# A change to a kernel

A Trainium2 kernel in raw Bass. Each change is traced through the code before it is run; then its result is given, and at the end why.

## The inputs

From the reference program:

~~~python
kernel_name = 'mk_adaln_d1_jaxref_r8_d071d9'
_drawn_inputs = setup_inputs
def setup_inputs(seed: int=0):
    np.random.seed(seed)
    _w = jnp.asarray
    def _L0_attn_setup():
        import jax, jax.numpy as jnp
        import numpy as np
        BLOCK_H = 32
        BLOCK_W = 32
        N_FEAT = 512
        K_FEAT = 512
        key = jax.random.key(seed)
        k1, k2, k3 = jax.random.split(key, 3)
        data = jax.random.normal(k1, (4, 128, K_FEAT), dtype=jnp.float32)
        weight = jax.random.normal(k2, (N_FEAT, K_FEAT), dtype=jnp.float32) * 0.02
        nb, kb = (N_FEAT // BLOCK_H, K_FEAT // BLOCK_W)
        block_pattern = jax.random.randint(k3, (nb, kb), 0, 2, dtype=jnp.int32)
        mask = jnp.repeat(jnp.repeat(block_pattern, BLOCK_H, axis=0), BLOCK_W, axis=1)
        return {'data': data, 'weight': weight, 'mask': mask}
    _L0_attn_in = _L0_attn_setup()
    def _L0_ffn_setup():
        import jax, jax.numpy as jnp
        import numpy as np
        HIDDEN = 512
        INTER = 1376
        SPARSITY = 0.5
        def _ternary_weight(key, out_dim, in_dim, sparsity):
            k_mask, k_sign = jax.random.split(key)
            nonzero = jax.random.bernoulli(k_mask, 1.0 - sparsity, (out_dim, in_dim))
            sign = jnp.where(jax.random.bernoulli(k_sign, 0.5, (out_dim, in_dim)), 1.0, -1.0)
            return (nonzero * sign).astype(jnp.float32)
        key = jax.random.key(seed)
        kx, kg, ku, kd, ksg, ksu, ksd = jax.random.split(key, 7)
        x = jax.random.normal(kx, (4, 256, HIDDEN), dtype=jnp.float32)
        Wg = _ternary_weight(kg, INTER, HIDDEN, SPARSITY)
        Wu = _ternary_weight(ku, INTER, HIDDEN, SPARSITY)
        Wd = _ternary_weight(kd, HIDDEN, INTER, SPARSITY)
        ag = jax.random.uniform(ksg, (INTER,), dtype=jnp.float32, minval=0.5, maxval=1.5) / np.sqrt(HIDDEN)
        au = jax.random.uniform(ksu, (INTER,), dtype=jnp.float32, minval=0.5, maxval=1.5) / np.sqrt(HIDDEN)
        ad = jax.random.uniform(ksd, (HIDDEN,), dtype=jnp.float32, minval=0.5, maxval=1.5) / np.sqrt(INTER)
        return {'x': x, 'Wg': Wg, 'Wu': Wu, 'Wd': Wd, 'ag': ag, 'au': au, 'ad': ad}
    _L0_ffn_in = _L0_ffn_setup()
    _L0_c = _w((lambda *s: np.random.randn(*s).astype(np.float32) * 0.05)(2, 512))
    _L0_wmod = _w((lambda *s: np.random.randn(*s).astype(np.float32) * 0.05)(512, 6 * 512) * 512 ** (-0.5))
    _d = {'L0_attn_data': _L0_attn_in['data'], 'L0_attn_weight': _L0_attn_in['weight'], 'L0_attn_mask': _L0_attn_in['mask'], 'L0_ffn_Wg': _L0_ffn_in['Wg'], 'L0_ffn_Wu': _L0_ffn_in['Wu'], 'L0_ffn_Wd': _L0_ffn_in['Wd'], 'L0_ffn_ag': _L0_ffn_in['ag'], 'L0_ffn_au': _L0_ffn_in['au'], 'L0_ffn_ad': _L0_ffn_in['ad'], 'L0_c': _L0_c, 'L0_wmod': _L0_wmod}
    _x0 = _d['L0_attn_data']
    _d['L0_attn_data'] = jax.random.normal(jax.random.fold_in(jax.random.key(seed), 1), (2, 512, 512), dtype=_x0.dtype)
    del _x0
    return _d
def setup_inputs(seed=0):
    import zlib
    import numpy as np
    out = dict(_drawn_inputs(seed))
    spreads = {}
    factors = {'L0_ffn_ag': 3.044, 'L0_ffn_au': 3.55, 'L0_ffn_ad': 3.581}
    for name, (base, spread) in spreads.items():
        noise = np.random.default_rng([zlib.crc32(name.encode()), seed]).standard_normal(out[name].shape)
        drawn = base * np.exp(spread * noise) if base else spread * noise
        out[name] = jnp.asarray(drawn.astype(out[name].dtype))
    for name, factor in factors.items():
        out[name] = (out[name] * factor).astype(out[name].dtype)
    return out
~~~

## The kernel

This version passes the check below. Parts that the changes do not touch are left out, as marked.

~~~python
from contextlib import ExitStack
import concourse.bass as bass
from concourse import mybir
F32 = mybir.dt.float32
F32R = mybir.dt.float32r
I32 = mybir.dt.int32
U16 = mybir.dt.uint16
U8 = mybir.dt.uint8
ALU = mybir.AluOpType
ACT = mybir.ActivationFunctionType
AX_X = mybir.AxisListType.X
AX_XY = mybir.AxisListType.XY
AX_C = mybir.AxisListType.C
P = 128
D = 512
KT = D // P
NB = 2
TT = 4
SEQ = TT * P
F = 1376
C = -(-F // P)
FT = F - (C - 1) * P
BLK = 32
NBLK = D // BLK
EPS = 1e-5
GATE_MIN = 0.25
STEPS = NB * C
WARM_UP = 17
BY_POOL = TT
SETS = 4
SET_OF = [0, 1, 1, 2]
GATE_AT = 2 * KT
BLK_BANK = [7, 6, 7, 6]
MOST = 3 * KT
H1_CHUNK = C + -NB * KT * SEQ // (3 * D)
TURN_CHUNK = H1_CHUNK - 4
GRP = P // BLK
XN_FIRST = 2 * TT
MOVES = [(i, j) for i in range(P // BLK) for j in range(P // BLK) if i != j]
BY_SYNC = 7
LAG = 2
FIRST_ALONE = [0, 3]
HELD = 4
HALF = D // 2
SHIFT = BLK + NB
CHECKS_AT = {0: 1, 1: 1, 2: 1, 3: 1, 4: 1, 5: 1}
FLAG_VECTOR_AT = {1: 1, 6: 2}
GROUPS = [(0, 3), (3, C - HELD), (C - HELD, C)]
GROUP_OF = [g for g, (a, b) in enumerate(GROUPS) for _ in range(a, b)]
def gu_bank(s, u):
    return 3 if (s, u) == (1, 1) else (2 * s + u + 2) % 3
def adaln_block(nc, x, att_w, att_mask, cond, mod_ln1, mod_ln2, mod_gate, w_gu, w_gu_tail, w_down,
                scales, scales_tail, down_scale, out):
    with ExitStack() as ctx:
        def sb(name, shape, dt=F32):
            return ctx.enter_context(nc.sbuf_tensor(name, shape, dt))
        def sem(name):
            return ctx.enter_context(nc.semaphore(name))
        xt = sb("xt", [P, NB * TT, D])
        xn = sb("xn", [P, TT, D])
# ... lines 61 to 65 left out
        modw = sb("modw", [P, 3, KT, D])
        rows = sb("rows", [P, 3, P])
        wffn = sb("wffn", [P, C, 3 * D])
# ... lines 69 to 85 left out
        gate_line = nc.dram_tensor("gate_line", (2, NB, KT, P), F32, kind="Internal").ap()
# ... lines 87 to 96 left out
        mv = sb("mv", [P, 2 * NB, TT, 2])
        veps = sb("veps", [P, 2 * NB, TT])
        rstd = sb("rstd", [P, 2 * NB, TT])
        mhalf = sb("mhalf", [P, TT])
        chk = sb("chk", [P, C])
        flagv = sb("flagv", [P, len(GROUPS)])
        flagm = sb("flagm", [1, len(GROUPS)])
        flags = sb("flags", [1, len(GROUPS)], I32)
        gates = maskt[:, :, :].bitcast(F32)
        early = wffn[:, TURN_CHUNK:H1_CHUNK, :].rearrange("p c n -> p (c n)")
        xq0 = early[:, 0:TT * D].rearrange("p (j n) -> p j n", n=TT * P)
        xb0 = early[:, TT * D:2 * TT * D].rearrange("p (i n) -> p i n", n=D)
        xturn = early[:, 2 * TT * D:3 * TT * D].rearrange("p (k s) -> p k s", s=SEQ)
        xq = modw[:, 0, :, :].rearrange("p t (j k c) -> p t j k c", j=P // BLK, k=KT)
        xb = modw[:, 1, :, :].rearrange("p t (i k c) -> p t i k c", i=P // BLK, k=KT)
        h1 = wffn[:, H1_CHUNK:C, :].rearrange("p c n -> p (c n)")[:, 0:NB * KT * SEQ]\
            .rearrange("p (b k t) -> p b k t", b=NB, k=KT)
        silu_g = awork[:, 0:2, :]
        inner = awork[:, 2:4, :]
        def raw_gu(c, u, k):
            return wffn[:, c, (u * KT + k) * P:(u * KT + k + 1) * P]
        def raw_d(c):
            return wffn[:, c, 2 * D:3 * D]
        def whi_d(s):
            return ht[:, 0, 1, 0, :] if s == STEPS - 1 else whi_dn[:, s % 3, :]
        def inner_part(s, part):
            return ht[:, 0, 0, part, :] if s == STEPS - 1 else in_split[:, s % 3, part, :]
        bank = [ctx.enter_context(nc.psum_tensor(f"bank{i}", [P, D], F32)) for i in range(8)]
# ... lines 125 to 135 left out
        tail_zero = sem("tail_zero")
# ... lines 137 to 140 left out
        rows_done = sem("rows_done")
# ... lines 142 to 165 left out
        msum_ok = sem("msum_ok")
        blk_done = sem("blk_done")
        keep_ok = sem("keep_ok")
        masked = sem("masked")
        bn_done = sem("bn_done")
        stats_ok = sem("stats_ok")
        veps_ok = sem("veps_ok")
        rstd_ok = sem("rstd_ok")
        xn_ok = sem("xn_ok")
        xt_done = sem("xt_done")
        h_first = sem("h_first")
        h_ok = sem("h_ok")
        h_hi = sem("h_hi")
        h_lo = sem("h_lo")
        att_done = sem("att_done")
        att_read = sem("att_read")
        x1_ok = sem("x1_ok")
        d_blocks = [sem(f"d_blocks{j}") for j in range(P // BLK)]
        kept_ok = sem("kept_ok")
        d_turn = [sem(f"d_turn{j}") for j in range(GRP)]
        checked = sem("checked")
        flagv_ok = sem("flagv_ok")
        flag_max = sem("flag_max")
        flag_ok = sem("flag_ok")
        wgu_hi = sem("wgu_hi")
        wd_hi = sem("wd_hi")
        gate_mm = sem("gate_mm")
        up_mm = sem("up_mm")
        silu_ok = sem("silu_ok")
        inner_ok = sem("inner_ok")
# ... lines 196 to 203 left out
        half_read = sem("half_read")
        def wait_down(eng, s):
            if s % C == C - 1:
                eng.wait_ge(acc_mm, TT * (s // C + 1))
            else:
                eng.wait_ge(down_mm, s - s // C + 1)
        def move_first(eng, n):
            i, j = MOVES[n]
            eng.dma_start(xb0[BLK * j:BLK * (j + 1), i, :], xq0[BLK * i:BLK * (i + 1), j, :])\
               .then_inc(d_turn[j], 16)
        def store_first_gate(eng):
            eng.wait_ge(gturn_ok, 1)
            line = gate_line[0].rearrange("b k i -> (b k) i")
            for g in range(GRP):
                eng.dma_start(line[:, g * BLK:(g + 1) * BLK], gturn[BLK * g:BLK * g + NB * KT, :])\
                   .then_inc(d_line[0], 16)
        def store_second_gate(eng):
            eng.wait_ge(gline_ok, 1)
            line = gate_line[1].rearrange("b k i -> (b k i)").rearrange("(n c) -> n c", c=BLK)
            eng.dma_start(line, gline[0:BLK, :]).then_inc(d_line[1], 16)
        block = ctx.enter_context(nc.Block())
        @block.sync
        def _(sp):
            for t in range(TT):
                sp.dma_start(xt[:, t, :], x[t * P:(t + 1) * P, :]).then_inc(d_x[t], 16)
            def load_mask(k):
                sp.dma_start(maskt[:, k, :], att_mask[k * P:(k + 1) * P, :]).then_inc(d_mask[k], 16)
            def load_ln1(k):
                sp.dma_start(modw[:, k // 2, 2 * (k % 2):2 * (k % 2) + 2, :], mod_ln1[k])\
                  .then_inc(d_ln1[k], 16)
            def load_att(k):
                sp.dma_start(awork[:, k, :], att_w[k * P:(k + 1) * P, :]).then_inc(d_att[k], 16)
            def load_x(t):
                sp.dma_start(xt[:, t, :], x[t * P:(t + 1) * P, :]).then_inc(d_x[t], 16)
# ... lines 238 to 248 left out
            load_ln1(3)
            sp.dma_start(modw[:, 2, :, :], mod_gate[0]).then_inc(d_gate[0], 16)
            load_mask(3)
            load_att(3)
            sp.wait_ge(rows_done, 2)
            sp.dma_start(modw[:, 0, 0:2, :], mod_ln2[0][:, 0:2, :]).then_inc(d_ln2[0], 16)
            sp.wait_ge(xn_ok, XN_FIRST + TT)
            for n in range(BY_SYNC):
                move_first(sp, n)
            sp.dma_start(modw[:, 0, 2:KT, :], mod_ln2[0][:, 2:KT, :]).then_inc(d_ln2[0], 16)
            sp.wait_ge(rows_done, 3)
            sp.dma_start(modw[:, 1, :, :], mod_ln2[1]).then_inc(d_ln2[1], 16)
            for c in range(C):
                if c == TURN_CHUNK:
                    sp.wait_ge(h_ok, 2 * TT)
                if c == H1_CHUNK:
                    sp.dma_start(modw[:, 2, :, :], mod_gate[1]).then_inc(d_gate[1], 16)
                    sp.wait_ge(att_done, NB * TT)
                if c < C - 1:
                    sp.dma_start(wffn[:, c, 0:2 * D], w_gu[c]).then_inc(d_ffn[c], 16)
                    sp.dma_start(raw_d(c), w_down[c * P:(c + 1) * P, :]).then_inc(d_ffn[c], 16)
                else:
                    sp.wait_ge(tail_zero, 1)
                    sp.dma_start(wffn[:, c, 0:2 * D].rearrange("p (n i) -> p n i", i=P)[:, :, 0:FT],
                                 w_gu_tail).then_inc(d_ffn[c], 16)
                    sp.dma_start(wffn[0:FT, c, 2 * D:3 * D], w_down[c * P:F, :])\
                      .then_inc(d_ffn[c], 16)
            sp.wait_ge(xn_ok, XN_FIRST + 3 * TT)
            for j in range(P // BLK):
                for i in range(P // BLK):
                    sp.dma_start(modw[BLK * j:BLK * (j + 1), 1, :, i * P:(i + 1) * P],
                                 modw[BLK * i:BLK * (i + 1), 0, :, j * P:(j + 1) * P]).then_inc(d_blocks[j], 16)
            store_second_gate(sp)
            sp.wait_ge(d_line[1], 16)
# ... lines 283 to 291 left out
        def _(pool):
            pool.memset(ident[:, :], 0.0).then_inc(ident_z, 1)
            pool.memset(mhalf[:, :], -0.5).then_inc(ident_z, 1)
            pool.wait_ge(ident_z, 2)
            pool.affine_select(out=ident[:, :], in_=ident[:, :], compare_op=ALU.not_equal, fill=1.0,
                               base=0, pattern=[[-1, P]], channel_multiplier=1).then_inc(ident_ok, 1)
            def inverse_deviation(q, half):
                two = slice(2 * half, 2 * half + 2)
                pool.wait_ge(veps_ok, 2 * q + half + 1)
                pool.tensor_tensor(rstd[:, q, two], veps[:, q, two], mhalf[:, 0:2], ALU.pow)\
                    .then_inc(rstd_ok, 1)
            def mask_weights(k):
                pool.wait_ge(d_att[k], 16)
                pool.wait_ge(keep_ok, k + 1)
                w = awork[:, k, :].rearrange("p (b i) -> p b i", i=BLK)
                pool.tensor_tensor(w, w, keep[:, k, :].unsqueeze(2).to_broadcast([P, NBLK, BLK]),
                                   ALU.mult).then_inc(masked, 1)
            def add_to_x(b, t):
                n = b * TT + t
                pool.wait_ge(att_read, n + 1)
                pool.tensor_tensor(xt[:, n, :], xt[:, n, :], xn[:, t, :], ALU.add).then_inc(x1_ok, 1)
            def make_flag(g):
                pool.wait_ge(flagv_ok, g + 1)
                pool.tensor_reduce(flagm[0:1, g:g + 1], flagv[:, g:g + 1], AX_C, ALU.max).then_inc(flag_max, 1)
                pool.wait_ge(flag_max, g + 1)
                pool.tensor_scalar(flags[0:1, g:g + 1], flagm[0:1, g:g + 1], 0.0, None, ALU.is_gt)\
                    .then_inc(flag_ok, 1)
            inverse_deviation(0, 0)
            inverse_deviation(0, 1)
            mask_weights(0)
            mask_weights(1)
            inverse_deviation(1, 0)
            inverse_deviation(1, 1)
            mask_weights(2)
            mask_weights(3)
            for b in range(NB):
                for t in range(TT):
                    add_to_x(b, t)
                inverse_deviation(2 + b, 0)
                if b == 1:
                    make_flag(1)
                inverse_deviation(2 + b, 1)
                if b == 1:
                    make_flag(2)
                if b == 0:
                    make_flag(0)
                    pool.wait_ge(att_done, NB * TT)
                    pool.memset(wffn[:, C - 1, :], 0.0).then_inc(tail_zero, 1)
            for n in range(BY_POOL):
                pool.wait_ge(acc_read, n + 1)
                pool.tensor_tensor(xt[:, n, :], xt[:, n, :], xn[:, n % TT, :], ALU.add)\
                    .then_inc(out_ok, 1)
        @block.scalar
        def _(act):
            act.dma_start(condt[:, :, :], cond).then_inc(d_cond, 16)
            act.dma_start(scal[:, 0:C - 1, :], scales).then_inc(d_small, 16)
            act.dma_start(adc[:, :], down_scale).then_inc(d_small, 16)
            act.wait_ge(zeroed, 2)
# ... lines 350 to 355 left out
            def copy_rows(n):
                act.wait_ge(rows_done, n + 1)
                if n == 0:
                    act.wait_ge(consts_ok, 5)
                if n == 3:
                    act.wait_ge(cols_done, 1)
                act.activation(rows[:, n % 3, :], bank[2 if n == 3 else 6][:, 0:P], ACT.Identity,
                               bias=onerow[:, 0:1]).then_inc(rows_copied, 1)
            def copy_gate(n, src):
                act.wait_ge(gate_done, n + 1)
                act.wait_ge(msum_ok, KT)
                act.activation(gates[:, n, :], src[:, :], ACT.Copy).then_inc(gate_ok, 1)
            def modulate(n):
                q, k = divmod(n, KT)
                layer, b = divmod(q, NB)
                act.wait_ge(xt_done, n + 1)
                act.wait_ge(modc_ok, SETS if layer else SET_OF[k] + 1)
                if q < 2:
                    dst = h1[:, b, k, :]
                else:
                    dst = hbuf[:, n % 2, :]
                    if n >= 10:
                        act.wait_ge(h_lo, n - 9)
                src = [bank[4 + n % 2][:, :], xturn[:, k, :], bank[n % 2][:, :], xn[:, k, :]][q]
                part = slice(0, SEQ)
                if n in FIRST_ALONE:
                    part = slice(P, SEQ)
                    act.activation(dst[:, 0:P], src[:, 0:P], ACT.Identity,
                                   bias=modc[:, layer, k, 2 + b:3 + b],
                                   scale=modc[:, layer, k, b:b + 1]).then_inc(h_first, 1)
                act.activation(dst[:, part], src[:, part], ACT.Identity,
                               bias=modc[:, layer, k, 2 + b:3 + b],
                               scale=modc[:, layer, k, b:b + 1]).then_inc(h_ok, 1)
            def check_chunk(c):
                act.wait_ge(d_ffn[c], 32)
                if c == C - 1:
                    act.wait_ge(tail_zero, 1)
                if c:
                    act.wait_ge(checked, c)
                low = wffn[:, c, :].bitcast(U16).rearrange("p (n h) -> p n h", h=2)[:, :, 0]
                act.activation(junk[:, :], low, ACT.Copy, accum_out=chk[:, c:c + 1])\
                   .then_inc(checked, 1)
            def round_gu(s):
                act.wait_ge(d_ffn[s % C], 32)
                if s >= 2:
                    act.wait_ge(up_mm, s - 1)
                act.activation(whi_gu[:, s % 2, :], wffn[:, s % C, 0:2 * D], ACT.Copy)\
                   .then_inc(wgu_hi, 1)
            def round_d(s):
                if s == STEPS - 1:
                    act.wait_ge(up_mm, C)
                elif s >= 3:
                    wait_down(act, s - 3)
                act.activation(whi_d(s), raw_d(s % C), ACT.Copy).then_inc(wd_hi, 1)
# ... lines 410 to 414 left out
            modulate(2)
            act.wait_ge(xn_ok, XN_FIRST + TT)
            move_first(act, BY_SYNC)
            move_first(act, BY_SYNC + 1)
# ... lines 419 to 426 left out
            modulate(5)
            modulate(6)
            modulate(7)
            act.wait_ge(d_line[0], 16 * GRP)
            act.dma_start(gates[:, 1, :], gate_line[0, 1].rearrange("k i -> (k i)").partition_broadcast(P))\
               .then_inc(d_gate_first, 16)
            check_chunk(next(check_at))
            copy_rows(3)
            check_chunk(next(check_at))
            modulate(8)
            modulate(9)
            check_chunk(next(check_at))
            modulate(10)
            modulate(11)
            round_gu(0)
            check_chunk(next(check_at))
            check_chunk(next(check_at))
            for s in range(STEPS):
                if s + 1 < STEPS:
                    round_gu(s + 1)
                if s == 0:
                    for _ in range(CHECKS_AT[s]):
                        check_chunk(next(check_at))
                act.wait_ge(gate_mm, s + 1)
                if s == 0:
                    act.wait_ge(d_small, 48)
                if s >= 2:
                    act.wait_ge(inner_ok, s - 1)
                act.activation(silu_g[:, s % 2, :], bank[gu_bank(s, 0)][:, :], ACT.Silu,
                               scale=scal[:, s % C, 0:1]).then_inc(silu_ok, 1)
# ... lines 457 to 471 left out
        def _(dve):
# ... lines 473 to 483 left out
            def stats(q, t):
                n = q * TT + t
                if q < 2:
                    dve.wait_ge(d_x[n], 16)
                else:
                    dve.wait_ge(x1_ok, n - NB * TT + 1)
                dve.bn_stats(bns[:, q, t, :], xt[:, n % (NB * TT), :]).then_inc(bn_done, 1)
                dve.wait_ge(bn_done, n + 1)
                dve.bn_aggr(mv[:, q, t, :], bns[:, q, t, :]).then_inc(stats_ok, 1)
                if t % 2:
                    dve.wait_ge(stats_ok, n + 1)
                    dve.tensor_scalar(veps[:, q, t - 1:t + 1], mv[:, q, t - 1:t + 1, 1], EPS, None, ALU.add)\
                       .then_inc(veps_ok, 1)
            def normalise_half(half, tiles):
                cols = slice(half * HALF, (half + 1) * HALF)
                for t in tiles:
                    if half == 0 and t % 2 == 0:
                        dve.wait_ge(rstd_ok, t // 2 + 1)
                        dve.wait_ge(stats_ok, t + 2)
                    dve.tensor_scalar(xn[:, t, cols], xt[:, t, cols], mv[:, 0, t, 0:1], rstd[:, 0, t:t + 1],
                                      ALU.subtract, ALU.mult).then_inc(xn_ok, 1)
            def normalise(q, tiles=range(TT)):
                if q == 2:
                    dve.wait_ge(xt_done, TT * q)
                if q >= 2:
                    dve.wait_ge(x1_ok, TT * (q - 1))
                if q == 3:
                    dve.wait_ge(rows_done, SETS)
                for t in tiles:
                    if t % 2 == 0:
                        dve.wait_ge(rstd_ok, 2 * q + t // 2 + 1)
                        dve.wait_ge(stats_ok, TT * q + t + 2)
                    dst, src = xn[:, t, :], xt[:, q % NB * TT + t, :]
                    if q % NB == 1:
                        dst = xq[:, t, :, :, :] if q == 3 else \
                            xq0.rearrange("p j (t k c) -> p t j k c", t=TT, c=BLK)[:, t, :, :, :]
                        dst = dst.rearrange("p j k c -> p k j c")
                        src = src.rearrange("p (k j c) -> p k j c", k=KT, c=BLK)
                    dve.tensor_scalar(dst, src, mv[:, q, t, 0:1], rstd[:, q, t:t + 1],
                                      ALU.subtract, ALU.mult).then_inc(xn_ok, 1)
            def keep_in_place(j):
                own = slice(BLK * j, BLK * (j + 1))
                dve.wait_ge(xn_ok, XN_FIRST + TT)
                dve.tensor_copy(xb0[own, j, :], xq0[own, j, :]).then_inc(kept_ok, 1)
            def transpose_first(k):
                if k == 0:
                    for j in range(GRP):
                        dve.wait_ge(d_turn[j], 16 * (GRP - 1))
                    dve.wait_ge(kept_ok, GRP)
                    dve.wait_ge(xt_done, TT)
                dve.transpose(xturn[:, k, :].rearrange("p (t i c) -> p i t c", t=TT, c=BLK),
                              xb0.rearrange("p i (t k c) -> p i t k c", t=TT, c=BLK)[:, :, :, k, :])\
                   .then_inc(xt_done, 1)
            def transpose_blocks(k):
                for j in range(P // BLK):
                    dve.wait_ge(d_blocks[j], 16 * (P // BLK))
                dve.wait_ge(xt_done, 3 * TT)
                dve.transpose(xn[:, k, :].rearrange("p (t i c) -> p t i c", t=TT, c=BLK), xb[:, :, :, k, :])\
                   .then_inc(xt_done, 1)
            def sum_mask(k):
                dve.wait_ge(d_mask[k], 16)
                dve.tensor_reduce(msum[:, k, :], maskt[:, k, :].rearrange("p (b i) -> p b i", i=BLK),
                                  AX_X, ALU.add).then_inc(msum_ok, 1)
            def keep_blocks(k):
                dve.wait_ge(blk_done, k + 1)
                dve.tensor_scalar(keep[:, k, :], bank[BLK_BANK[k]][:, 0:NBLK], 0.0, None, ALU.is_gt)\
                   .then_inc(keep_ok, 1)
            def sum_columns(use, src, first, count, dst):
                dve.wait_ge(cols_done, use + 1)
                part = src[:, 0:P].rearrange("p (j r) -> p r j", r=BLK)[:, first * NB:(first + count) * NB, :]
                return dve.tensor_reduce(dst, part, AX_X, ALU.add)
            def mod_columns(n):
                if n == SETS - 1:
                    dst = modc[:, 1, :, :]
                else:
                    dst = modc[:, 0, SET_OF.index(n):SET_OF.index(n) + SET_OF.count(n), :]
                sum_columns(n, bank[3 if n == SETS - 1 else 7], 0, 2 * dst.shape[1],
                            dst.rearrange("p k v -> p (k v)")).then_inc(modc_ok, 1)
            def gate_sums():
                sum_columns(SETS - 2, bank[7], GATE_AT, KT,
                            colv[:, :, :].rearrange("p i b -> p (i b)")).then_inc(cols_ok, 1)
            def split(n):
                b, k = divmod(n - NB * KT, KT)
                i = n - NB * KT + 1
                dve.wait_ge(h_ok, n + 1)
                dve.tensor_copy(ht[:, b, k, 0, :], hbuf[:, n % 2, :]).then_inc(h_hi, 1)
                dve.wait_ge(h_hi, i)
                dve.tensor_tensor(ht[:, b, k, 1, :], hbuf[:, n % 2, :],
                                  ht[:, b, k, 0, :].bitcast(F32), ALU.subtract).then_inc(h_lo, 1)
            def guard_first_gate():
                dve.wait_ge(cols_ok, 1)
                g = colv[:, :, :]
                dve.tensor_scalar(gscr[:, :, :], g, 0.0, 0.5, ALU.is_ge, ALU.subtract).then_inc(gate_s, 1)
                dve.wait_ge(gate_s, 1)
                dve.scalar_tensor_tensor(gcol[:, :, :], gscr[:, :, :], 2.0, g, ALU.mult, ALU.mult)\
# ... lines 579 to 586 left out
            def second_gate_products(b):
                dve.wait_ge(silu_c, 1)
                dve.wait_ge(d_gate[1], 16)
                for j in range(KT):
                    w, c = modw[:, 2, j, :], sc[:, j, b:b + 1]
                    if j == 0:
                        dve.tensor_scalar(gates[:, b, :], w, c, None, ALU.mult).then_inc(gate2_part, 1)
                    else:
                        dve.wait_ge(gate2_part, KT * b + j)
                        dve.scalar_tensor_tensor(gates[:, b, :], w, c, gates[:, b, :], ALU.mult, ALU.add)\
                           .then_inc(gate2_part, 1)
            def second_gate_sums():
                dve.wait_ge(gate2_part, NB * KT)
                turned = gates[:, NB:2 * NB, :].rearrange("p b n -> p (b n)")
                dve.transpose(turned, gates[:, 0:NB, :].rearrange("p b n -> p (b n)")).then_inc(gate2_turned, 1)
                dve.wait_ge(gate2_turned, 1)
                dve.tensor_reduce(gsum[:, :], turned.rearrange("p (n i) -> p n i", i=BLK), AX_X, ALU.add)\
                   .then_inc(gate2_sum, 1)
# ... lines 605 to 634 left out
            def gate_linear(b, t):
                n = b * TT + t
                dve.wait_ge(att_done, n + 1)
                dve.wait_ge(xt_done, 3 * TT if b else TT)
                if b:
                    dve.wait_ge(d_gate_first, 16)
                    dve.wait_ge(x1_ok, TT)
                else:
                    dve.wait_ge(gate_ok, 1)
                dve.scalar_tensor_tensor(xn[:, t, :], bank[4 * b + t][:, :], 2.0, gates[:, b, :],
                                         ALU.mult, ALU.mult).then_inc(att_read, 1)
            def flag_vector(g):
                a, z = GROUPS[g]
                dve.wait_ge(checked, z)
                dve.tensor_reduce(flagv[:, g:g + 1], chk[:, a:z], AX_X, ALU.max)\
                   .then_inc(flagv_ok, 1)
            def ffn_inner(s):
# ... lines 652 to 658 left out
                dve.scalar_tensor_tensor(inner[:, s % 2, :], bank[gu_bank(s, 1)][:, :],
                                         scal[:, c, 1:2], silu_g[:, s % 2, :],
                                         ALU.mult, ALU.mult).then_inc(inner_ok, 1)
                dve.wait_ge(inner_ok, s + 1)
                if 3 <= s < STEPS - 1:
                    wait_down(dve, s - 3)
# ... lines 665 to 669 left out
            def gate_ffn(b, t):
                n = b * TT + t
                dve.wait_ge(acc_mm, n + 1)
                dve.wait_ge(d_gates, 16)
                dve.wait_ge(h_ok, 4 * TT)
                if b:
                    dve.wait_ge(out_ok, TT)
                dve.scalar_tensor_tensor(xn[:, t, :], bank[4 + t][:, :], 2.0, gates[:, 2 + b, :],
                                         ALU.mult, ALU.mult).then_inc(acc_read, 1)
            for t in range(TT):
                stats(0, t)
# ... lines 681 to 703 left out
            for t in range(TT):
                gate_linear(0, t)
            transpose_first(1)
            transpose_first(2)
            transpose_first(3)
            for t in range(TT):
                stats(2, t)
            normalise(2)
            mod_columns(3)
            split(8)
            split(9)
            flag_vector(0)
            split(10)
            split(11)
            for s in range(STEPS):
                if s == 0:
                    for t in range(TT):
                        gate_linear(1, t)
                if s in FLAG_VECTOR_AT:
                    flag_vector(FLAG_VECTOR_AT[s])
                ffn_inner(s)
                if s == 0:
# ... lines 726 to 752 left out
            for i, src in enumerate((bank[7], bank[3])):
                cols = slice(i * HALF, (i + 1) * HALF)
                dve.wait_ge(half_mm, i + 1)
                dve.scalar_tensor_tensor(xn[:, TT - 1, cols], src[:, cols], 2.0, gates[:, 3, cols],
                                         ALU.mult, ALU.mult).then_inc(half_read, 1)
                dve.wait_ge(half_read, i + 1)
                dve.tensor_tensor(xt[:, n, cols], xt[:, n, cols], xn[:, TT - 1, cols], ALU.add)\
                   .then_inc(out_last, 1)
        @block.tensor
        def _(pe):
            def mod_rows(blocks, dst):
                for i, (at, source) in enumerate(blocks):
                    for j in range(KT):
                        last = pe.matmul(dst[BLK * j:BLK * (j + 1), 0:P], sc[:, j, at * BLK:(at + 1) * BLK],
                                         source(j), start=(i == 0), stop=(i == len(blocks) - 1))
                last.then_inc(rows_done, 1)
            def ln1_block(k, v):
                m = modw[:, k // 2, 2 * (k % 2):2 * (k % 2) + 2, :].rearrange("p a n -> p (a n)")
                return lambda j: m[:, (2 * j + v) * P:(2 * j + v + 1) * P]
            def modw_block(slot, i):
                return lambda j: modw[:, slot, j, i * P:(i + 1) * P]
            def rows_first():
                pe.wait_ge(silu_c, 1)
                pe.wait_ge(d_ln1[0], 16)
                mod_rows([(v, ln1_block(0, v)) for v in range(2)], bank[6])
            def rows_second():
                pe.wait_ge(d_ln1[1], 16)
                pe.wait_ge(d_ln1[2], 16)
                pe.wait_ge(rows_copied, 1)
                mod_rows([(2 * k + v, ln1_block(k + 1, v)) for k in range(2) for v in range(2)], bank[6])
            def rows_third():
                pe.wait_ge(d_ln1[3], 16)
                pe.wait_ge(d_gate[0], 16)
                pe.wait_ge(rows_copied, 2)
                pe.wait_ge(keep_ok, 2)
                mod_rows([(v, ln1_block(3, v)) for v in range(2)] +
                         [(GATE_AT + i, modw_block(2, i)) for i in range(KT)], bank[6])
            def rows_last():
                pe.wait_ge(d_ln2[0], 32)
                pe.wait_ge(d_ln2[1], 16)
                pe.wait_ge(att_read, 3)
                mod_rows([(KT * slot + i, modw_block(slot, i)) for slot in range(2) for i in range(KT)], bank[2])
            def columns(n):
                pe.wait_ge(rows_copied, n + 1)
                if n == SETS - 1:
                    pe.wait_ge(att_read, 4)
                else:
                    pe.wait_ge(keep_ok, [1, 1, 3][n])
                    if n:
                        pe.wait_ge(modc_ok, n)
                dst = bank[3 if n == SETS - 1 else 7]
                pe.transpose(dst[:, 0:P], rows[:, n % 3, :], ident[:, :]).then_inc(cols_done, 1)
            def mask_blocks(k):
                pe.wait_ge(msum_ok, k + 1)
                pe.wait_ge(consts_ok, 5)
                if k % 2:
                    pe.wait_ge(rows_copied, 2 if k == 1 else 3)
                elif k:
                    pe.wait_ge(keep_ok, k)
                    pe.wait_ge(modc_ok, 2)
                pe.matmul(bank[BLK_BANK[k]][:, 0:NBLK], blkones[:, :], msum[:, k, :], start=True, stop=True)\
                  .then_inc(blk_done, 1)
            def transposes(n, tiles=range(TT)):
                q, k = divmod(n, KT)
                dst = bank[4 + n % 2] if q == 0 else bank[n % 2]
                if k == 0:
                    pe.wait_ge(xn_ok, XN_FIRST + TT * q if q else TT)
                if n == 2:
                    pe.wait_ge(xn_ok, XN_FIRST)
                if q == 2 and k < 2:
                    pe.wait_ge(att_read, k + 1)
                elif n >= 2:
                    pe.wait_ge(h_ok, n - 1)
                for t in tiles:
                    last = pe.transpose(dst[:, t * P:(t + 1) * P], xn[:, t, k * P:(k + 1) * P],
                                        ident[:, :])
                if TT - 1 in tiles:
                    last.then_inc(xt_done, 1)
            def linear(b, k, t):
                alone = TT * b + k in FIRST_ALONE
                if t == 0 and alone:
                    pe.wait_ge(h_first, FIRST_ALONE.index(k) + 1)
                if t == (1 if alone else 0):
                    pe.wait_ge(h_ok, TT * b + k + 1)
                if t == 0:
                    if b == 0:
                        pe.wait_ge(masked, k + 1)
                if b == 1 and k == 0:
                    if t < 2:
                        pe.wait_ge(h_ok, 3 + t)
                    if t == 2:
                        pe.wait_ge(gate_ok, 1)
                last = pe.matmul(bank[4 * b + t][:, :], h1[:, b, k, t * P:(t + 1) * P],
                                 awork[:, k, :], start=(k == 0), stop=(k == KT - 1))
                if k == KT - 1:
                    last.then_inc(att_done, 1)
            general = []
            def load_flag(g):
                pe.wait_ge(flag_ok, g + 1)
                general.append(pe.value_load(flags[0:1, g:g + 1], min_val=0, max_val=1))
            def gate_up_product(s, u, k, part, native):
                b, c = divmod(s, C)
                w = whi_gu[:, s % 2, (u * KT + k) * P:(u * KT + k + 1) * P]
                h = ht[:, b, k, part, :]
                if native:
                    w, h = raw_gu(c, u, k), h.bitcast(F32)
                return pe.matmul(bank[gu_bank(s, u)][:, :], w, h, start=(k == 0 and part == 0),
                                 stop=(k == KT - 1 and part == 1))
            def gate_up_first():
                pe.wait_ge(wgu_hi, 1)
                pe.wait_ge(modc_ok, SETS)
                pe.wait_ge(h_ok, 11)
                def products(native):
                    for k in range(KT):
                        for part in range(2):
                            pe.wait_ge(h_lo if part else h_hi, k + 1)
                            for u in range(2):
                                last = gate_up_product(0, u, k, part, native)
                                if k == KT - 1 and part == 1:
                                    last.then_inc(up_mm if u else gate_mm, 1)
                with pe.If(general[0]):
                    products(True)
                with pe.Else():
                    products(False)
            def gate_up(s):
                b, c = divmod(s, C)
                pe.wait_ge(wgu_hi, s + 1)
                def products(native):
                    for u, done in ((0, gate_mm), (1, up_mm)):
                        if u == 1 and s > 1:
                            pe.wait_ge(silu_ok, s)
                        for k in range(KT):
                            if c == 0 and u == 0:
                                pe.wait_ge(h_lo, TT * b + k + 1)
                            for part in range(2):
                                last = gate_up_product(s, u, k, part, native)
                        last.then_inc(done, 1)
                if s == 1:
                    pe.wait_ge(h_ok, 12)
                else:
                    pe.wait_ge(inner_ok, s - 1)
                with pe.If(general[GROUP_OF[c]]):
                    products(True)
                with pe.Else():
                    products(False)
            def down_half(s, i, native):
                c = s % C
                cols = slice(i * HALF, (i + 1) * HALF)
                for part in range(2):
                    h = inner_part(s, part)[:, (TT - 1) * P:TT * P]
# ... lines 903 to 907 left out
                if c == C - 1:
                    last.then_inc(half_mm, 1)
                elif i == 1 and s < STEPS - HELD:
                    last.then_inc(down_mm, 1)
            def down_product(s, t, native):
                b, c = divmod(s, C)
                for part in range(2):
# ... lines 915 to 920 left out
                if c == C - 1:
                    last.then_inc(acc_mm, 1)
                elif t == TT - 1:
                    last.then_inc(down_mm, 1)
            def down(s):
                b, c = divmod(s, C)
                pe.wait_ge(in_lo, s + 1)
                pe.wait_ge(wd_hi, s + 1)
                if c == 0:
                    if b == 0:
                        pe.wait_ge(att_read, 2 * TT)
                    else:
                        pe.wait_ge(acc_read, TT)
                        pe.wait_ge(h_ok, 4 * TT)
                def products(native):
                    for t in range(TT - b):
                        down_product(s, t, native)
                    if b == 1:
                        for i in range(2):
                            down_half(s, i, native)
                with pe.If(general[GROUP_OF[c]]):
                    products(True)
                with pe.Else():
                    products(False)
# ... lines 945 to 948 left out
                def products(native):
                    for s in (o, p, a):
                        down_product(s, 0, native)
                    for s in (o, p):
                        down_product(s, 1, native)
                    pe.wait_ge(in_lo, z + 1)
                    pe.wait_ge(wd_hi, z + 1)
                    down_product(z, 0, native)
                    for s in (a, z):
                        down_product(s, 1, native)
                    for s in (o, p, a, z):
                        down_product(s, 2, native)
                    for i in range(2):
                        for s in (o, p, a, z):
                            down_half(s, i, native)
# ... lines 964 to 967 left out
            def gate_first():
                pe.wait_ge(gate_m, 1)
                pe.wait_ge(keep_ok, KT)
                for k in range(KT):
                    last = pe.transpose(bank[6][:, k * P:(k + 1) * P],
                                        gfin[:, k:k + 1].to_broadcast([P, P]), ident[:, :])
                last.then_inc(gate_done, 1)
            pe.wait_ge(ident_ok, 1)
            for _ in range(WARM_UP):
# ... lines 977 to 997 left out
            for k in range(KT):
                for t in range(TT):
                    linear(1, k, t)
                    if (k, t) == (1, 1):
                        rows_last()
                    if (k, t) == (1, 2):
                        columns(SETS - 1)
                    if (k, t) == (1, 3):
                        transposes(8)
                        transposes(9)
                    if (k, t) == (2, 0):
                        transposes(10)
                    if (k, t) == (2, 3):
                        transposes(11)
                    if (k, t) == (3, 3):
                        load_flag(0)
            for s in range(STEPS):
                for g in range(1, len(GROUPS)):
                    if s == GROUPS[g][0]:
                        load_flag(g)
                if s == 0:
                    gate_up_first()
                else:
                    gate_up(s)
                if LAG <= s < STEPS - HELD + LAG:
                    down(s - LAG)
            down_last()
def kernel(L0_attn_data, L0_attn_weight, L0_attn_mask, L0_ffn_Wg, L0_ffn_Wu, L0_ffn_Wd, L0_ffn_ag,
           L0_ffn_au, L0_ffn_ad, L0_c, L0_wmod):
    import numpy as np
    from concourse import bacc
    from concourse.bass_utils import run_bass_kernel_spmd
    def c_(a):
        return np.ascontiguousarray(a)
# ... lines 1032 to 1035 left out
    def ln_weights(scale, shift):
        w = wmod[:, :, [scale, shift], :].reshape(KT, P, 2, KT, P)
        return w.transpose(3, 1, 0, 2, 4)
# ... lines 1039 to 1059 left out
    args = [nc.dram_tensor(f"in_{name}", a.shape, mybir.dt.from_np(a.dtype), kind="ExternalInput").ap()
            for name, a in arrays.items()]
    args.append(nc.dram_tensor("out_0", (NB * SEQ, D), F32, kind="ExternalOutput").ap())
# ... lines 1063 to 1066 left out
~~~

## The check

Each version is built for the chip and then run in the instruction-level simulator with its race detector on. The run must end, and the outputs must be finite and agree with the reference within bounds. A version can fail by a data race, a semaphore race, a deadlock, NaN or inf, wrong values, a read of memory that it has not written, or a refusal by the build. The simulator fills memory that was never written with NaN and refuses most reads of bytes that still belong to an earlier tile.

## Change 1, to the kernel above

~~~diff
--- before.py
+++ after.py
@@ -38,14 +38,16 @@
 XN_FIRST = 2 * TT
 MOVES = [(i, j) for i in range(P // BLK) for j in range(P // BLK) if i != j]
 BY_SYNC = 7
+BY_SYNC_SECOND = 8
+BY_PE = 2
 LAG = 2
 FIRST_ALONE = [0, 3]
 HELD = 4
 HALF = D // 2
 SHIFT = BLK + NB
-CHECKS_AT = {0: 1, 1: 1, 2: 1, 3: 1, 4: 1, 5: 1}
-FLAG_VECTOR_AT = {1: 1, 6: 2}
-GROUPS = [(0, 3), (3, C - HELD), (C - HELD, C)]
+CHECKS_AT = {0: 1, 1: 1, 2: 1, 3: 1, 4: 2, 5: 2}
+FLAG_VECTOR_AT = {2: 1, 4: 2, 6: 3}
+GROUPS = [(0, 3), (3, 5), (5, C - HELD), (C - HELD, C)]
 GROUP_OF = [g for g, (a, b) in enumerate(GROUPS) for _ in range(a, b)]
 def gu_bank(s, u):
     return 3 if (s, u) == (1, 1) else (2 * s + u + 2) % 3
@@ -107,6 +109,9 @@
         xq0 = early[:, 0:TT * D].rearrange("p (j n) -> p j n", n=TT * P)
         xb0 = early[:, TT * D:2 * TT * D].rearrange("p (i n) -> p i n", n=D)
         xturn = early[:, 2 * TT * D:3 * TT * D].rearrange("p (k s) -> p k s", s=SEQ)
+        xq1 = gates[:, NB:2 * NB, :].rearrange("p b n -> p (b n)").rearrange("p (j n) -> p j n", j=GRP)
+        xb1 = xn[:, :, BY_PE * P:D]
+        xturn_second = modw[:, 2, 0:KT - BY_PE, :]
         xq = modw[:, 0, :, :].rearrange("p t (j k c) -> p t j k c", j=P // BLK, k=KT)
         xb = modw[:, 1, :, :].rearrange("p t (i k c) -> p t i k c", i=P // BLK, k=KT)
         h1 = wffn[:, H1_CHUNK:C, :].rearrange("p c n -> p (c n)")[:, 0:NB * KT * SEQ]\
@@ -172,6 +177,7 @@
         veps_ok = sem("veps_ok")
         rstd_ok = sem("rstd_ok")
         xn_ok = sem("xn_ok")
+        xn_head = sem("xn_head")
         xt_done = sem("xt_done")
         h_first = sem("h_first")
         h_ok = sem("h_ok")
@@ -182,6 +188,8 @@
         x1_ok = sem("x1_ok")
         d_blocks = [sem(f"d_blocks{j}") for j in range(P // BLK)]
         kept_ok = sem("kept_ok")
+        d_second = [sem(f"d_second{j}") for j in range(GRP)]
+        kept_second = sem("kept_second")
         d_turn = [sem(f"d_turn{j}") for j in range(GRP)]
         checked = sem("checked")
         flagv_ok = sem("flagv_ok")
@@ -211,6 +219,10 @@
             i, j = MOVES[n]
             eng.dma_start(xb0[BLK * j:BLK * (j + 1), i, :], xq0[BLK * i:BLK * (i + 1), j, :])\
                .then_inc(d_turn[j], 16)
+        def move_second(eng, n):
+            i, j = MOVES[n]
+            eng.dma_start(xb1[BLK * j:BLK * (j + 1), i, :], xq1[BLK * i:BLK * (i + 1), j, :])\
+               .then_inc(d_second[j], 16)
         def store_first_gate(eng):
             eng.wait_ge(gturn_ok, 1)
             line = gate_line[0].rearrange("b k i -> (b k) i")
@@ -259,9 +271,14 @@
             sp.wait_ge(rows_done, 3)
             sp.dma_start(modw[:, 1, :, :], mod_ln2[1]).then_inc(d_ln2[1], 16)
             for c in range(C):
+                if c == GROUPS[0][1]:
+                    sp.wait_ge(xn_ok, XN_FIRST + 2 * TT)
+                    for n in range(BY_SYNC_SECOND):
+                        move_second(sp, n)
                 if c == TURN_CHUNK:
                     sp.wait_ge(h_ok, 2 * TT)
                 if c == H1_CHUNK:
+                    sp.wait_ge(h_ok, 3 * KT)
                     sp.dma_start(modw[:, 2, :, :], mod_gate[1]).then_inc(d_gate[1], 16)
                     sp.wait_ge(att_done, NB * TT)
                 if c < C - 1:
@@ -327,16 +344,13 @@
             for b in range(NB):
                 for t in range(TT):
                     add_to_x(b, t)
-                inverse_deviation(2 + b, 0)
                 if b == 1:
-                    make_flag(1)
-                inverse_deviation(2 + b, 1)
-                if b == 1:
-                    make_flag(2)
-                if b == 0:
-                    make_flag(0)
                     pool.wait_ge(att_done, NB * TT)
                     pool.memset(wffn[:, C - 1, :], 0.0).then_inc(tail_zero, 1)
+                inverse_deviation(2 + b, 0)
+                inverse_deviation(2 + b, 1)
+                for g in ((1, 2, 3) if b else (0,)):
+                    make_flag(g)
             for n in range(BY_POOL):
                 pool.wait_ge(acc_read, n + 1)
                 pool.tensor_tensor(xt[:, n, :], xt[:, n, :], xn[:, n % TT, :], ALU.add)\
@@ -376,7 +390,10 @@
                     dst = hbuf[:, n % 2, :]
                     if n >= 10:
                         act.wait_ge(h_lo, n - 9)
+                turned = q == 2 and k >= BY_PE
                 src = [bank[4 + n % 2][:, :], xturn[:, k, :], bank[n % 2][:, :], xn[:, k, :]][q]
+                if turned:
+                    src = xturn_second[:, k - BY_PE, :]
                 part = slice(0, SEQ)
                 if n in FIRST_ALONE:
                     part = slice(P, SEQ)
@@ -433,16 +450,18 @@
             check_chunk(next(check_at))
             copy_rows(3)
             check_chunk(next(check_at))
+            act.wait_ge(xn_ok, XN_FIRST + 2 * TT)
+            for n in range(BY_SYNC_SECOND, len(MOVES)):
+                move_second(act, n)
             modulate(8)
             modulate(9)
             check_chunk(next(check_at))
+            round_gu(0)
+            round_gu(1)
             modulate(10)
             modulate(11)
-            round_gu(0)
-            check_chunk(next(check_at))
-            check_chunk(next(check_at))
             for s in range(STEPS):
-                if s + 1 < STEPS:
+                if 0 < s < STEPS - 1:
                     round_gu(s + 1)
                 if s == 0:
                     for _ in range(CHECKS_AT[s]):
@@ -514,6 +533,13 @@
                         dve.wait_ge(rstd_ok, 2 * q + t // 2 + 1)
                         dve.wait_ge(stats_ok, TT * q + t + 2)
                     dst, src = xn[:, t, :], xt[:, q % NB * TT + t, :]
+                    if q == 2:
+                        head = slice(0, BY_PE * P)
+                        dve.tensor_scalar(xn[:, t, head], src[:, head], mv[:, q, t, 0:1], rstd[:, q, t:t + 1],
+                                          ALU.subtract, ALU.mult).then_inc(xn_head, 1)
+                        dst = xq1.rearrange("p j (t k c) -> p t j k c", t=TT, c=BLK)[:, t, :, :, :]\
+                            .rearrange("p j k c -> p k j c")
+                        src = src[:, BY_PE * P:D].rearrange("p (k j c) -> p k j c", k=KT - BY_PE, c=BLK)
                     if q % NB == 1:
                         dst = xq[:, t, :, :, :] if q == 3 else \
                             xq0.rearrange("p j (t k c) -> p t j k c", t=TT, c=BLK)[:, t, :, :, :]
@@ -525,6 +551,21 @@
                 own = slice(BLK * j, BLK * (j + 1))
                 dve.wait_ge(xn_ok, XN_FIRST + TT)
                 dve.tensor_copy(xb0[own, j, :], xq0[own, j, :]).then_inc(kept_ok, 1)
+            def keep_second(j):
+                own = slice(BLK * j, BLK * (j + 1))
+                dve.wait_ge(xn_ok, XN_FIRST + 2 * TT)
+                dve.wait_ge(x1_ok, TT)
+                dve.tensor_copy(xb1[own, j, :], xq1[own, j, :]).then_inc(kept_second, 1)
+            def transpose_second(k):
+                if k == BY_PE:
+                    for j in range(GRP):
+                        dve.wait_ge(d_second[j], 16 * (GRP - 1))
+                    dve.wait_ge(kept_second, GRP)
+                    dve.wait_ge(rows_done, SETS)
+                    dve.wait_ge(xt_done, 2 * TT + BY_PE)
+                dve.transpose(xturn_second[:, k - BY_PE, :].rearrange("p (t i c) -> p i t c", t=TT, c=BLK),
+                              xb1.rearrange("p i (t k c) -> p i t k c", t=TT, c=BLK)[:, :, :, k - BY_PE, :])\
+                   .then_inc(xt_done, 1)
             def transpose_first(k):
                 if k == 0:
                     for j in range(GRP):
@@ -710,9 +751,13 @@
                 stats(2, t)
             normalise(2)
             mod_columns(3)
+            for j in range(GRP):
+                keep_second(j)
             split(8)
             split(9)
             flag_vector(0)
+            transpose_second(2)
+            transpose_second(3)
             split(10)
             split(11)
             for s in range(STEPS):
@@ -816,7 +861,7 @@
                 q, k = divmod(n, KT)
                 dst = bank[4 + n % 2] if q == 0 else bank[n % 2]
                 if k == 0:
-                    pe.wait_ge(xn_ok, XN_FIRST + TT * q if q else TT)
+                    pe.wait_ge(xn_head if q else xn_ok, TT)
                 if n == 2:
                     pe.wait_ge(xn_ok, XN_FIRST)
                 if q == 2 and k < 2:
@@ -861,13 +906,15 @@
             def gate_up_first():
                 pe.wait_ge(wgu_hi, 1)
                 pe.wait_ge(modc_ok, SETS)
-                pe.wait_ge(h_ok, 11)
+                pe.wait_ge(h_ok, NB * KT + BY_PE)
                 def products(native):
-                    for k in range(KT):
+                    for k, s in ((0, 0), (0, 1), (1, 0), (1, 1), (2, 0), (3, 0), (2, 1), (3, 1)):
+                        if (k, s) == (0, 1):
+                            pe.wait_ge(wgu_hi, 2)
                         for part in range(2):
                             pe.wait_ge(h_lo if part else h_hi, k + 1)
                             for u in range(2):
-                                last = gate_up_product(0, u, k, part, native)
+                                last = gate_up_product(s, u, k, part, native)
                                 if k == KT - 1 and part == 1:
                                     last.then_inc(up_mm if u else gate_mm, 1)
                 with pe.If(general[0]):
@@ -879,7 +926,7 @@
                 pe.wait_ge(wgu_hi, s + 1)
                 def products(native):
                     for u, done in ((0, gate_mm), (1, up_mm)):
-                        if u == 1 and s > 1:
+                        if u == 1:
                             pe.wait_ge(silu_ok, s)
                         for k in range(KT):
                             if c == 0 and u == 0:
@@ -887,10 +934,7 @@
                             for part in range(2):
                                 last = gate_up_product(s, u, k, part, native)
                         last.then_inc(done, 1)
-                if s == 1:
-                    pe.wait_ge(h_ok, 12)
-                else:
-                    pe.wait_ge(inner_ok, s - 1)
+                pe.wait_ge(inner_ok, s - 1)
                 with pe.If(general[GROUP_OF[c]]):
                     products(True)
                 with pe.Else():
@@ -1005,10 +1049,6 @@
                     if (k, t) == (1, 3):
                         transposes(8)
                         transposes(9)
-                    if (k, t) == (2, 0):
-                        transposes(10)
-                    if (k, t) == (2, 3):
-                        transposes(11)
                     if (k, t) == (3, 3):
                         load_flag(0)
             for s in range(STEPS):
@@ -1017,7 +1057,7 @@
                         load_flag(g)
                 if s == 0:
                     gate_up_first()
-                else:
+                elif s > 1:
                     gate_up(s)
                 if LAG <= s < STEPS - HELD + LAG:
                     down(s - LAG)
~~~

### Trace

1. The diff, hunk by hunk:
 - Constants: BY_SYNC_SECOND=8, BY_PE=2. GROUPS becomes (0,3),(3,5),(5,7),(7,11). CHECKS_AT and FLAG_VECTOR_AT change.
 - Views: xq1 on gates[2:4], xb1 on xn columns 256:512, xturn_second on modw slot 2 rows 0:2.
 - Semaphores xn_head, d_second[4], kept_second; helper move_second.
 - SP: eight moves at c=3; a wait of h_ok 12 at c=H1_CHUNK.
 - Pool: tail memset moves into b=1, and flags follow both inverse_deviation calls.
 - ACT: modulate(10), (11) read xturn_second; moves 8..11 are issued; round_gu(0), (1) run before modulate(10).
 - DVE: normalise(2) splits head and tail; keep_second and transpose_second are added.
 - PE: transposes(10), (11) go; steps 0 and 1 share gate_up_first; waits in gate_up change.

2. Shapes and values. gates[2:4] holds 1024 columns, so xq1 is [128,4,256], and 256 = t4·k2·c32. The destination after "p j k c -> p k j c" is [128,2,4,32], equal to src[:,256:512] viewed as (k j c). xq1[32i+r,j,t,k,c] holds token 128t+32i+r, feature 256+128k+32j+c. A move puts it at xb1[32j+r,i,t,k,c]. The 32x32 block transpose gives row 32j+c, column 128t+32i+r, which is feature-major h for k+2. The Trainium skill says a VectorE transpose works in 32x32 blocks, as this needs. modulate(10) picks xturn_second row 0, modulate(11) row 1: the right features.

3. Is anything still in gates[2:4] when xq1 is written? It aliases maskt, whose printed reader is sum_mask on DVE, finished before attention weights could be masked. ACT fills row 0, a DMA row 1. The later writer, second_gate_sums, is on DVE; transpose_second has by then waited for all twelve moves, and the copies were waited for through kept_second. That hazard does not arise.

4. xn columns 256:512. gate_linear(0) filled them and Pool's add_to_x read them. normalise(2) has `dve.wait_ge(x1_ok, TT * (q - 1))`, that is 4. xn_ok runs 8 after the halves, 12 after q=1, 16 after q=2; both movers wait for XN_FIRST+8=16, so Pool has read. PE transposes(8), (9) read columns 0:256 only. keep_second writes rows j, slot i=j; moves fill i≠j. Each j receives three moves, 48, matching `16 * (GRP - 1)`. The skill says only a full DMA increment shows data landed; full totals are waited for here.

5. Who next overwrites xn? gate_linear(1,t) waits xt_done 12: 4 from q=0, 4 from transpose_first, 2 PE, 2 transpose_second. normalise(2) waits for 8 before PE gets xn_head 4, and transpose_second waits for 10 before its own increments. Thus modulate(8..11), waiting for 9, 10, 11, 12, cannot be met by the wrong engine's increment.

6. modw slot 2. Mod_gate[0] was read by rows_third; transpose_second waits rows_done 4, which covers it. rows_last reads slots 0 and 1. SP's reload with mod_gate[1] now follows `sp.wait_ge(h_ok, 3 * KT)`, so ACT has finished reading for n=10 and 11.

7. Does the SP wait cycle? H1_CHUNK = 11+(-4096//1536) = 8; TURN_CHUNK = 4. h_ok 12 needs modulate(11). ACT before that checks chunks 0,1,2 and rounds chunks 0,1: all loaded before SP's c=3 stop. That stop needs normalise(2), which uses Pool's b=0 work and no chunk past 2. transpose_second follows flag_vector(0), which needs checked 3; ACT does that after modulate(9). No cycle in the printed lines.

8. gate_up_first. Banks: (0,0)=2, (0,1)=0, (1,0)=1, (1,1)=3. Banks 0 and 1 were the targets of transposes 8 and 9, read by modulate 8 and 9; the new wait is h_ok 10, enough because 10 and 11 no longer use PSUM. Bank 3 was read by mod_columns(3): modc_ok 4. Bank 2 was read by copy_rows(3) before columns(3) could run. Each bank's group starts once, at k=0, part 0, and ends at k=3, part 1, so bank-wide clearing of the written bits hits only its own group.

9. Counts there. Step 0 ends at (3,0) with gate_mm 1, up_mm 1; step 1 at (3,1) with 2 and 2. wgu_hi 2 is waited for before (0,1). h_hi and h_lo waits of 1..4 are met by splits 8..11; the order 2,3,2,3 is harmless. round_gu(2) waits up_mm 1, when slot 0's last product is done. Raw chunk 1 is in group 0, so general[0] is right.

10. gate_up from s=2: inner_ok 1 frees bank 0, silu_ok 2 frees bank 1. At s=3, inner_ok 2 covers what it covered before. `u == 1` without s>1 is the same for s≥2. round_gu in the loop covers s=1..20, giving 2..21; with the two early ones, 22.

11. Checks: 3 before the loop plus 1+1+1+1+2+2=8 is 11. Group 1 needs checked 5, reached at ACT s=1, and DVE asks at s=2; group 2 needs 7, reached at s=3, asked at s=4; group 3 needs 11, reached at s=5, asked at s=6. PE loads at 3, 5 and 7. DVE's turn at s=2, 4, 6 never needs the PE step being held.

12. Can Pool's new order hang? make_flag(1) follows inverse_deviation(3,1), which needs veps from stats(3,3). PE at s=3 needs that flag. Where DVE runs stats(3,·) is left out after `if s == 0:`; if the last came after ffn_inner(3), it would lock, but no printed line places it there. The tail memset now follows add_to_x(1,·) and att_done 8; check_chunk(10) at s=5 and SP's c=10 both wait tail_zero 1, with nothing in between feeding back.

13. The flag buffers grow by 4 bytes a partition each, six semaphores are added, and down_last's choice of flag is left out. New DVE operands lie in SBUF with matching quadrants, and DMA operands avoid PSUM.

14. No fault follows from printed lines. The riskiest new access is the moves into xn's tail while other engines use xn; xn_ok 16 behind x1_ok 4 closes it, with xt_done 12 at the far end. The remaining doubt is the hidden place of stats(3,·) against load_flag(1). The forecast is a pass.

Verdict before the run: it passes the check (chance of passing: 77 in 100).

### Result

The version passed the check.

## Why change 1 passed

A near version deadlocked:

~~~text
DeadlockException: Deadlock detected!
simulate(): machine quiescent with 9 timeline(s) still parked — deadlock:
  The program has branches, so an instruction said to be still to come may never run.
  Core 0: PE is stuck at I-1808 (TensorLoad, kernel.py:901): flag_ok (Sem205) is 3 and must be >= 4. Everything found on this core that adds to it has run; PL I-218 (TensorScalarPtr, kernel.py:334) is the last in program order.
  Core 0: PL is stuck at I-220 (TensorTensor, kernel.py:360): acc_read (Sem216) is 0 and must be >= 1. DVE I-1009 (TensorScalarPtr, kernel.py:722) would add 1, but comes 59 instructions after I-907, where DVE is stuck; 6 more instructions would add to it.
[cut]
~~~

From that version to this one:

~~~diff
--- before.py
+++ after.py
@@ -349,11 +349,7 @@
                     pool.memset(wffn[:, C - 1, :], 0.0).then_inc(tail_zero, 1)
                 inverse_deviation(2 + b, 0)
-                if b == 1:
-                    make_flag(1)
                 inverse_deviation(2 + b, 1)
-                if b == 1:
-                    make_flag(2)
-                if b == 0:
-                    make_flag(0)
+                for g in ((1, 2, 3) if b else (0,)):
+                    make_flag(g)
             for n in range(BY_POOL):
                 pool.wait_ge(acc_read, n + 1)
~~~

The diff raises `GROUPS` from three entries to four. PE therefore runs `load_flag(0)` and then `load_flag(1)`, `load_flag(2)`, `load_flag(3)` at steps 3, 5 and 7. Each one waits with `pe.wait_ge(flag_ok, g + 1)`, so the last needs 4.

Only `make_flag` on Pool raises `flag_ok`, by 1 per call. The line that keeps the count right is `for g in ((1, 2, 3) if b else (0,)):` followed by `make_flag(g)`: one call for b = 0 and three for b = 1, four in all. On DVE, `FLAG_VECTOR_AT = {2: 1, 4: 2, 6: 3}` with the earlier `flag_vector(0)` supplies the four `flagv_ok` increments.

The near version kept explicit calls for flags 0, 1 and 2 only. Its message fits: PE waits for `flag_ok` >= 4, the value is 3, and everything found that adds to it has run. Pool has gone past its flags to I-220, where `acc_read` is 0, behind a DVE that is itself stuck.

The rule is from the code: a semaphore's increments must add up to at least what its largest wait asks. The kernel before the change had three groups and three calls, so the same explicit lines sufficed there. The near version also placed flag 1 between the two `inverse_deviation` calls; its run does not show that this order matters.

On a chip. No chip run of this version is shown, and a pass in the simulator leaves that open.

The trace in hindsight. Steps 11 and 12 decided most: they follow `checked` 5, 7 and 11 to the three later flags and PE's loads at steps 3, 5 and 7. Neither counts Pool's calls against `len(GROUPS)`; "make_flag(1) follows inverse_deviation(3,1)" is right, but the total of four calls for the wait of 4 is never set down. Step 14 names the moves into `xn` as riskiest, while the near version broke at the flag count. Step 12 left open where stats(3,·) runs, on left-out lines; the pass settles that it does not hang here. Step 13 leaves `down_last`'s flag choice unseen.

To carry over. When a change adds an entry to a list that sets how many flags are loaded, count the calls that produce each flag on every engine in the chain against the largest wait, especially where the producer's indices are written out by hand.
